# A change to a kernel

A Trainium2 kernel in raw Bass for eight cores. Each change is traced through the code before it is run; then its result is given, and at the end why.

## The inputs

From the reference program:

~~~python
kernel_name = 'mk_seq_preln_d1_jaxref_1024_35d2e1'
def setup_inputs(seed: int = 0):
    np.random.seed(seed)
    _w = jnp.asarray
    def _L0_attn_setup():
        import jax, jax.numpy as jnp
        import numpy as np
        EMBED = 1024
        N_HEAD = 16
        HEAD_DIM = EMBED // N_HEAD
        key = jax.random.key(seed)
        ks = jax.random.split(key, 9)
        def xavier(k, shape, fan_in, fan_out):
            bound = float(np.sqrt(6.0 / (fan_in + fan_out)))
            return jax.random.uniform(k, shape, jnp.float32, -bound, bound)
        x = jax.random.normal(ks[0], (4, 2048, EMBED), jnp.float32)
        wq = xavier(ks[1], (N_HEAD, EMBED, HEAD_DIM), EMBED, HEAD_DIM)
        wk = xavier(ks[2], (N_HEAD, EMBED, HEAD_DIM), EMBED, HEAD_DIM)
        wv = xavier(ks[3], (N_HEAD, EMBED, HEAD_DIM), EMBED, HEAD_DIM)
        bq = jnp.zeros((N_HEAD, 1, HEAD_DIM), jnp.float32)
        bk = jnp.zeros((N_HEAD, 1, HEAD_DIM), jnp.float32)
        bv = jnp.zeros((N_HEAD, 1, HEAD_DIM), jnp.float32)
        bnd = 1.0 / float(np.sqrt(EMBED))
        wo = jax.random.uniform(ks[4], (EMBED, EMBED), jnp.float32, -bnd, bnd)
        bo = jax.random.uniform(ks[5], (EMBED,), jnp.float32, -bnd, bnd)
        return {'x': x, 'wq': wq, 'bq': bq, 'wk': wk, 'bk': bk, 'wv': wv, 'bv': bv, 'wo': wo, 'bo': bo}
    _L0_attn_in = _L0_attn_setup()
    def _L0_ffn_setup():
        import jax, jax.numpy as jnp
        import numpy as np
        D_IN, D_HID = (1024, 4096)
        def _ternary(key, shape):
            return jax.random.randint(key, shape, -1, 2).astype(jnp.float32)
        def _tlin(x, w, s):
            return jnp.einsum('bsi,oi->bso', x, w) * s
        key = jax.random.key(seed)
        ks = jax.random.split(key, 12)
        inv = lambda fan: 1.0 / np.sqrt(fan).astype(np.float32)
        return {'x': jax.random.normal(ks[0], (4, 2048, D_IN), dtype=jnp.float32), 'w1_w': _ternary(ks[1], (D_HID, D_IN)), 'w1_s': jax.random.uniform(ks[2], (D_HID,), dtype=jnp.float32) * inv(D_IN), 'w2_w': _ternary(ks[3], (D_HID, D_IN)), 'w2_s': jax.random.uniform(ks[4], (D_HID,), dtype=jnp.float32) * inv(D_IN), 'h1_w': _ternary(ks[5], (D_HID, D_HID)), 'h1_s': jax.random.uniform(ks[6], (D_HID,), dtype=jnp.float32) * inv(D_HID), 'h2_w': _ternary(ks[7], (D_HID, D_HID)), 'h2_s': jax.random.uniform(ks[8], (D_HID,), dtype=jnp.float32) * inv(D_HID), 'w3_w': _ternary(ks[9], (D_IN, D_HID)), 'w3_s': jax.random.uniform(ks[10], (D_IN,), dtype=jnp.float32) * inv(D_HID)}
    _L0_ffn_in = _L0_ffn_setup()
    _d = {
        "L0_attn_x": _L0_attn_in["x"],
        "L0_attn_wq": _L0_attn_in["wq"],
        "L0_attn_bq": _L0_attn_in["bq"],
        "L0_attn_wk": _L0_attn_in["wk"],
        "L0_attn_bk": _L0_attn_in["bk"],
        "L0_attn_wv": _L0_attn_in["wv"],
        "L0_attn_bv": _L0_attn_in["bv"],
        "L0_attn_wo": _L0_attn_in["wo"],
        "L0_attn_bo": _L0_attn_in["bo"],
        "L0_ffn_w1_w": _L0_ffn_in["w1_w"],
        "L0_ffn_w1_s": _L0_ffn_in["w1_s"],
        "L0_ffn_w2_w": _L0_ffn_in["w2_w"],
        "L0_ffn_w2_s": _L0_ffn_in["w2_s"],
        "L0_ffn_h1_w": _L0_ffn_in["h1_w"],
        "L0_ffn_h1_s": _L0_ffn_in["h1_s"],
        "L0_ffn_h2_w": _L0_ffn_in["h2_w"],
        "L0_ffn_h2_s": _L0_ffn_in["h2_s"],
        "L0_ffn_w3_w": _L0_ffn_in["w3_w"],
        "L0_ffn_w3_s": _L0_ffn_in["w3_s"],
    }
    _x0 = _d["L0_attn_x"]
    _d["L0_attn_x"] = jax.random.normal(jax.random.fold_in(jax.random.key(seed), 1), (8, 2048, 1024), dtype=_x0.dtype)
    del _x0
    return _d
~~~

## The kernel

This version passes the check below. Parts that the changes do not touch are left out, as marked.

~~~python
import itertools
import numpy as np
from contextlib import ExitStack
import concourse.bass as bass
import concourse.mybir as mybir
from concourse.bass_utils import run_bass_kernel_spmd
F32 = mybir.dt.float32
BF16 = mybir.dt.bfloat16
AF = mybir.ActivationFunctionType
ALU = mybir.AluOpType
AX = mybir.AxisListType
B, S, D, H, E, HID = 8, 2048, 1024, 16, 64, 4096
KD = D // 128
KH = HID // 128
NPAIR = H // 2
TC = S // 128
# ... lines 17 to 19 left out
ARENA_SIZE = 211968
NBOTH = 5
UNITS = ([(j, h) for j in range(NBOTH) for h in range(2)] + [(j, 0) for j in range(NBOTH, 8)]
         + [(j, 1) for j in range(NBOTH, 8)])
BLOCKS = [(j, 2 * h + b) for j, h in UNITS for b in range(2)]
NB = len(BLOCKS)
NS = NB * TC
# ... lines 27 to 32 stand in the diff
def side_items():
    out = []
    def window(a, b, *part):
        out.extend((x, a, b) for x in part)
    for j in range(1, 8):
        both = j <= NBOTH
        window(KSTEP * (j - 1), KSTEP * j - 4,
               *([("q", j - 1, 1)] if both else []), ("k", j, 0),
               *([("nq", j - 1, 1)] if both else []), ("k", j, 1), ("nk", j, 0), ("q", j, 0),
               ("nk", j, 1), *([("v", 2 * j - 2), ("v", 2 * j - 1)] if j <= 4 else []), ("nq", j, 0))
    window(7 * KSTEP, OSTART - 10, ("q", NBOTH, 1))
# ... lines 44 to 53 stand in the diff
    jobs, users, left, came = {}, {}, {}, {}
    def job(name, eng, us, after, prio, lag):
        jobs[name] = (eng, us, prio, lag)
        left[name] = len(after)
        came[name] = 0.0
        for a in after:
            users.setdefault(a, []).append(name)
    for c in range(TC):
        g = [i for i, (a, b) in enumerate(GROUPS) if a <= c < b][0]
        job(("x", c), "in", 0.0, [], 0, 0.0)
        job(("bn", c), "DVE", 1.6, [("x", c)], (2, c), 0.1)
# ... lines 65 to 68 left out
        job(("kv", c), "DVE", 0.7, [("v", c)], (3, c), 0.1)
    job(("wv", 0), "in", 0.0, [], 0, 0.0)
    for g, (a, b) in enumerate(GROUPS):
        job(("ve", g), "DVE", 0.2, [("bn", b - 1)], (1, g), 0.1)
        job(("rw", g), "ACT", 0.5, [("ve", g)], (0, g), 0.1)
        job(("nw", g), "DVE", 1.35, [("rw", g)], (0, g), 0.1)
    for x, (w, blk) in enumerate((("k", 0), ("q", 0), ("k", 1), ("q", 1), ("k", 2), ("k", 3))):
        after = [("kt", 4 * blk + 3)] + ([("kq", x - 1 if x == 5 else x - 2)] if x >= 2 else [])
        job(("qk", x), "PE", 1.74, after, (2 if x < 5 else 0, x), 0.2)
        job(("kq", x), "ACT", 0.7, [("qk", x)], (2 if x < 5 else 0, x), 0.1)
    for x, need in enumerate((("kq", 3), ("kq", 3), ("kq", 5))):
        job(("sq", x), "DVE", 0.75, [need] + ([("nm", 0)] if x == 2 else []), (2, 20 + x) if x < 2 else (0, 20), 0.1)
        job(("nm", x), "PE", 0.43, [("sq", x)] + ([("fm", x - 1)] if x else [("kq", 4)]), (1, x), 0.2)
        job(("fm", x), "DVE", 1.5, [("nm", x)], (2, 30 + x) if x < 2 else (0, 30), 0.1)
    soon = [(LANDS[n[1]] if n[0] == "x" else LANDS[TC] if n[0] == "wv" else 0.0, n) for n in jobs if not left[n]]
    ready = {"PE": [], "ACT": [], "DVE": []}
# ... lines 85 to 89 left out
    while ("fm", 2) not in begun:
        for t, n in sorted(y for y in soon if y[0] <= now + 1e-9):
            soon.remove((t, n))
            if jobs[n][0] == "in":
                for u in users[n]:
                    left[u] -= 1
                    if not left[u]:
                        soon.append((now, u))
                continue
            ready[jobs[n][0]].append(n)
# ... lines 100 to 136 left out
def timetable(side, norms, late_values):
# ... lines 138 to 140 left out
    def job(name, eng, us, after, prio, lag=None):
        after = [a for a in after if a is not None]
        eng_of[name], took[name], left[name], rank[name] = eng, us, len(after), prio
        late[name] = {"PE": 0.27, "ACT": 0.08, "DVE": 0.1, "SP": 2.3}[eng] if lag is None else lag
        users.setdefault(name, [])
        for a in after:
            users.setdefault(a, []).append(name)
    for c in late_values:
        job(("vs", c, 0), "PE", 1.75, [("vk", c - 2)] if c - 2 in late_values else [], (1, -50.0 + c))
        job(("vk", c), "DVE", 0.7, [("vs", c, 0)], (0, 0))
    for it in range(NS):
        I, c = divmod(it, TC)
        j, qb = BLOCKS[I]
        h = qb // 2
        after = [("E", it - 2) if it >= 2 else None]
        if it % 32 == 0 and (j or h):
            after += [("F", at[("q", j, h)])] + ([("F", at[("k", j, 1)])] if j and not h else [])
        job(("S", it), "PE", 0.216, after, (0, 0))
        after = [("S", it)] + ([("V", it - NPB, 0), ("V", it - NPB, 1)] if it >= NPB else [])
        if it % 32 == 0:
            after += [("M", x) for x in (norms.index(("nq", j, h)), norms.index(("nk", j, 1))) if x >= 3]
        job(("E", it), "ACT", 1.1, after, (1, it))
        after = [("E", it)] + ([("C", I - 1)] if c == 0 and I else [])
        if I == 0 and c in late_values:
            after += [("vk", c)]
        if c == 0 and j == 4 and h == 0:
            after += [("F", at[("v", 7)])]
        for o in range(2):
            job(("V", it, o), "PE", 0.216, after, (1, it + VLAG))
        if c == TC - 1 and I < NB - 1:
            job(("C", I), "DVE", 1.4, [("V", it, 0), ("V", it, 1), ("D", I - 2) if I >= 2 else None], (0, 0))
            job(("DR", I), "SP", 1.1, [("C", I), ("RC", I - 1) if I else None], (0, it), 4.5)
            job(("RC", I), "DVE", 0.25, [("DR", I)], (1, 0))
            job(("DB", I), "SP", 4.5, [("RC", I), ("D", I - 1) if I else None], (0, it), 6.5)
            job(("D", I), "DVE", 1.4, [("DB", I)], (2, 0))
    total, done = {}, {}
    for x, a, b in side:
        total[a] = total.get(a, 0) + 2 * rounds_of(x) + 6
    for x, (item, a, b) in enumerate(side):
        kind, nr = item[0], rounds_of(item)
        free = ("F", x - 1) if x else None
        want = done.get(a, 0)
        done[a] = want + 2 * nr + 6
        if kind == "l":
            job(("R", x, 0), "PE", 1.0, [free, ("ST", KD - 1)], (1, a))
            job(("F", x), "DVE", 2.2, [("R", x, 0)], (1, 0))
            job(("VA", item[1]), "DVE", 1.0, [("F", x)], (1, 0))
            continue
        for r in range(2 * nr):
# ... lines 190 to 195 stand in the diff
        last = [("R", x, 2 * nr - 1)]
        if kind in ("q", "k"):
            n = norms.index(("n" + kind,) + item[1:])
            job(("F", x), "DVE", 1.3, last, (1, 0))
# ... lines 200 to 205 stand in the diff
            job(("M", n), "DVE", 0.5, [("F", x)], (1, 0))
        else:
            m = item[1]
            job(("F", x), "DVE", 1.5, last + ([("ST", m - 1)] if m else []), (1, 0))
            job(("ST", m), "DVE", 4.2 if m else 2.8, [("F", x)], (3, 0))
            for y in (2 * m, 2 * m + 1):
                job(("X", y), "SP", 0.6, [("F", x)], (1, y), 4.0)
    for y in range(16):
        job(("A", y), "DVE", 1.4, [("RS", 0)], (4, y))
    job(("RT", 0), "ACT", 2.4, [("VA", 0), ("VA", 1)], (0, 0), 0.2)
    job(("RS", 0), "DVE", 4.8, [("RT", 0)], (1, 0))
    engines = ("PE", "ACT", "DVE", "SP")
# ... lines 218 to 226 left out
    while n_left:
        for t, n in [y for y in soon if y[0] <= now + 1e-9]:
            soon.remove((t, n))
            if n in gate:
                held.add(n)
            else:
                ready[eng_of[n]].append(n)
        moved = False
        for e in engines:
            while ready[e] and busy[e] <= now + 1e-9:
# ... lines 237 to 247 left out
                else:
                    steps[e][step["PE" if e == "PE" else "ACT"]].append(pick)
# ... lines 250 to 275 left out
def build_nc():
# ... lines 277 to 282 left out
    wo_d = nc.dram_tensor("wo", [128, 8192], F32, kind="ExternalInput").ap()
# ... lines 284 to 305 left out
    bo_sb = nc.alloc_sbuf_tensor("bo_sb", [128, 8], F32)[:]
# ... lines 307 to 321 left out
    xres = at("xres", 131072, 2048, F32)
# ... lines 323 to 343 left out
    bqs = at("bqs", 177152, 8, F32)
# ... lines 345 to 373 left out
    with es:
# ... lines 375 to 383 left out
        idx_of = {it_: x for x, it_ in enumerate(items)}
        norms = [("nq", 0, 0), ("nk", 0, 0), ("nk", 0, 1)] + [x for x in items if x[0] in ("nq", "nk")]
        norm_no = {x: i for i, x in enumerate(norms)}
        pf_before = [sum(1 for y in items[:x] if y[0] != "o") for x in range(len(items) + 1)]
# ... lines 388 to 390 left out
        for p in itertools.chain(*steps["PE"]):
            if p[0] == "V":
                seen[p[1]] = seen.get(p[1], 0) + 1
# ... lines 394 to 398 left out
        done_at, used_at, sent_at = {}, {}, {}
        for it, jobs in enumerate(steps["DVE"]):
            for p in jobs:
                if p[0] == "F":
# ... lines 403 to 407 left out
        for it, jobs in enumerate(steps["SP"]):
            for p in jobs:
                if p[0] == "DB":
                    sent_at[p[1]] = it
        def quiet_block(free, used):
            y = min(I for I in sent_at if sent_at[I] >= free)
# ... lines 414 to 419 left out
        def wkey(w, j, h):
            return ("q4", j) if w == "q" and h == 1 and NBOTH <= j <= 6 else (w, j)
# ... lines 422 to 424 left out
        def vbase(c, j):
            return (((j // 4) * TC + c) * 4 + j % 4) * 192
        def v_out(c, grp):
            o = vbase(c, 4 * grp)
            return v_sb[:, o:o + 768].rearrange("p (j t e) -> p j t e", t=3, e=64)[:, :, 0:3:2, :]
        def x2p(b, m):
            if b < 2:
                return x2a[b][:, m * 512:(m + 1) * 512]
# ... lines 433 to 439 stand in the diff
                   "xr0", "xr1", "xr2", "xr3", "x2e", "st0", "st1", "va", "lnx", "rl", "xn0",
                   "wp", "sqa", "l1", "l1r", "ln1", "acc1", "va1", "rl1", "sa1",
                   "xe0", "xe1", "xe2", "xe3", "xe4", "xe5", "xe6", "xe7"):
            sem[nm] = es.enter_context(nc.semaphore("a_" + nm))
        NP = 16
        NP3 = KD // 2
        worder = [m for i in range(NP) for m in (i, i + NP)]
# ... lines 447 to 450 left out
        for hf in range(2):
            stages.append(("w12", hf, dict(cur), list(free), None, None))
            for lay in ("h1", "h2"):
                nxt = {"B11": free[0], "B22": free[1], "T1": cur["T1"], "T3": cur["T3"],
                       "T4": cur["T4"], "T6": cur["B22"], "T7": cur["B11"]}
                stages.append((lay, hf, dict(cur), list(free), nxt, g0))
# ... lines 457 to 459 left out
            stages.append(("w3", hf, dict(cur), list(free), None, g0))
# ... lines 461 to 481 left out
        def landed(p, name):
# ... lines 483 to 500 left out
        with nc.psum_tensor("ps_f", [128, 4096], F32) as ps_f:
            def bank(g, name):
                o = (g % 2) * 2048 + {"Y": 0, "Z": 1, "X": 2, "W": 3}[name] * 512
                return ps_f[:, o:o + 512]
            def half(c, which):
                o = (c % 2) * 2048 + which * 1024
                return ps_f[:, o:o + 1024]
            def pbank(b):
# ... lines 509 to 525 stand in the diff
                                ).then_inc(sem[landed], 16)
                @blk.gpsimd
                def _(g):
                    def load_w(w, j):
                        b, val = wbuf[(w, j)]
                        src = (wk_d if w == "k" else wq_d)[:, j * 1024:(j + 1) * 1024]
                        g.dma_start(wqk[:, b * 1024:(b + 1) * 1024], src).then_inc(sem["wb%d" % b], 16)
# ... lines 533 to 547 left out
                    loads = []
                    for w, j, b in wloads[4:]:
                        u = last_user(*content[b])
                        first_use = min(used_at[x] for x, y in enumerate(items)
                                        if y[0] in ("q", "k") and wkey(*y) == (w, j))
                        y = quiet_block(done_at[u - 1], first_use) if u else None
                        loads.append((done_at[u - 1] if u else -1, w, j, u, y))
                        content[b] = (w, j)
                    v_done = done_at[idx_of[("v", 7)]]
# ... lines 557 to 562 stand in the diff
                            g.wait_ge(sem["pd"], idx_of[("v", 7)] + 1)
# ... lines 564 to 569 stand in the diff
                            g.wait_ge(sem["dc"], 32 * (y + 1))
# ... lines 571 to 586 stand in the diff
                    def load_x(c):
                        if c >= 8:
                            sy.wait_ge(sem["xt"], c - 7)
                        sy.dma_start(xin(c), xtm_d[c]).then_inc(sem["x%d" % (c % 8)], 16)
                    load_x(0)
                    load_x(1)
                    sy.dma_start(bqs, bq_d).then_inc(sem["bqk"], 16)
# ... lines 594 to 597 left out
                    for c in range(8, TC):
                        load_x(c)
                    for dst, src in ((ones_f, ones_c), (bo_sb, bo_d), (s1_sb, s1_d), (s2_sb, s2_d),
# ... lines 601 to 608 left out
                    def den_rep(I):
# ... lines 610 to 613 left out
                        if I >= 1:
                            sy.wait_ge(sem["ml"], 2 * I)
# ... lines 616 to 619 left out
                    def store_x2(m, b):
                        sy.wait_ge(sem["x2e"], 2 * m + b + 1)
                        sy.dma_start(x2hbm[:, m * S + b * 512: m * S + (b + 1) * 512],
                                     x2p(b, m)).then_inc(sem["st0"], 16)
# ... lines 624 to 633 left out
                    for x in range(16):
                        b, m = 2 + x // 8, x % 8
                        sy.wait_ge(sem["x2e"], 16 + x + 1)
                        sy.dma_start(x2hbm[:, m * S + b * 512: m * S + (b + 1) * 512],
                                     x2p(b, m)).then_inc(sem["st1"], 16)
                @blk.tensor
                def _(t):
# ... lines 641 to 668 left out
                    def v_chunk(c):
                        t.wait_ge(sem["te"], c + 1)
                        t.wait_ge(sem["wv0"], 16)
# ... lines 672 to 703 left out
                    def scores(it):
                        I, c = it // TC, it % TC
                        j, qb = blocks[I]
                        if it == 0:
                            t.wait_ge(sem["qe"], 6)
                            t.wait_ge(sem["te"], TC)
                        elif it % 32 == 0:
                            need = [("q", j, qb // 2)] + ([("k", j, 1)] if j else [])
                            t.wait_ge(sem["pf"], max(pf_before[idx_of[y] + 1] for y in need))
# ... lines 713 to 724 left out
                    def values(a, o):
                        I, c = a // TC, a % TC
                        j, qb = blocks[I]
                        n = val["n"]
                        if o != val["way"]:
                            t.wait_ge(sem["rnd"], n)
                        t.wait_ge(sem["exp"], a + 1)
                        if a == 0:
                            t.wait_ge(sem["rd"], 3)
                            t.wait_ge(sem["vone"], 1)
# ... lines 735 to 738 left out
                        if c == 0 and j == 4:
                            t.wait_ge(sem["vone"], 2)
                            t.wait_ge(sem["pf"], pf_before[idx_of[("v", 7)] + 1])
                        ins = None
                        for p0 in (0, 64):
                            hh = (p0 // 64) ^ o
                            v0 = vbase(c, j) + hh * 64
                            ins = t.matmul(
                                pbank(4 + hh), v_sb[p0:p0 + 64, v0:v0 + 128],
                                pbuf[p0:p0 + 64, (a % NPB) * 1024 + hh * 512:(a % NPB) * 1024 + (hh + 1) * 512],
                                start=(n == 32 * I), stop=(n == 32 * I + 31))
                        ins.then_inc(sem["rnd"], 1)
                        val["way"], val["n"] = o, n + 1
                    def banks_free(x):
                        if x == 0:
                            t.wait_ge(sem["vev"], TC)
                        elif items[x - 1][0] == "o":
                            t.wait_ge(sem["x2e"], 2 * items[x - 1][1] + 2)
                        else:
                            t.wait_ge(sem["pf"], pf_before[x])
                    def side_operands(item, u, p0, k):
                        kind = item[0]
                        if kind in ("q", "k"):
                            b, val = wbuf[wkey(*item)]
                            h = item[2]
                            return (wqk[p0:p0 + 64, b * 1024 + k * 128: b * 1024 + (k + 1) * 128],
                                    xnh[h][p0:p0 + 64, k * 1024 + u * 512: k * 1024 + (u + 1) * 512])
                        if kind == "v":
                            c = 2 * item[1] + u
# ... lines 768 to 775 stand in the diff
                                q2buf[norm_no[item] % 2][p0:p0 + 64, u * 512:(u + 1) * 512])
                    def side_round(x, r):
                        item = items[x]
                        kind = item[0]
                        if kind == "l":
                            banks_free(x)
                            t.wait_ge(sem["acc1"], 2 * (item[1] + 1))
                            t.wait_ge(sem["cst"], 16 * 7)
                            t.matmul(pbank(6), ones_f, lnacc[0][:, item[1] * 1024: item[1] * 1024 + 512],
                                     start=True, stop=True)
# ... lines 786 to 792 stand in the diff
                                b, val = wbuf[wkey(*item)]
# ... lines 794 to 801 stand in the diff
                        second = r >= nr
                        if r == nr:
                            t.wait_ge(sem["ab"], x + 1)
                        k = r % nr
                        ins = None
                        for p0 in (0, 64):
                            u = (p0 // 64) ^ (1 if second else 0)
                            lhs, rhs = side_operands(item, u, p0, k)
                            ins = t.matmul(pbank(6 + u), lhs, rhs, start=(k == 0 and not second),
                                           stop=(k == nr - 1 and second))
                        if r == nr - 1:
                            ins.then_inc(sem["ab"], 1)
                        elif r == 2 * nr - 1:
# ... lines 815 to 825 left out
                def _(sc):
# ... lines 827 to 844 left out
                    def keep_qk(x):
                        w, blk_ = qk0[x]
                        sc.wait_ge(sem["bqs"], 2)
                        sc.wait_ge(sem["qp"], x + 1)
                        sc.activation((q_sb if w == "q" else k_sb)[:, blk_ * 512:(blk_ + 1) * 512],
                                      pbank(qk0_bank[x]), AF.Identity, scale=QS,
                                      bias=(bqs if w == "q" else bks)[:, 0:1]).then_inc(sem["qe"], 1)
# ... lines 852 to 860 left out
                    for it in range(NS):
# ... lines 862 to 864 left out
                        if it >= NPB:
                            sc.wait_ge(sem["rnd"], rounds_until[it - NPB])
# ... lines 867 to 877 left out
                def ln_mean_var(v, h, b, p0, p1, done_sem):
# ... lines 879 to 883 left out
                    v.scalar_tensor_tensor(vb, p1, 1.0 / D, vb, ALU.mult, ALU.subtract).then_inc(done_sem, 1)
# ... lines 885 to 896 left out
                def _(v):
                    vones = v_sb.rearrange("p (s t e) -> p s t e", t=3, e=64)
                    v.memset(vones[:, 0:64, 1, :], 1.0).then_inc(sem["vone"], 1)
# ... lines 900 to 935 left out
                    def squares(y):
                        x = norm_no[y]
                        kind, j, h = y
                        if x >= 5:
                            v.wait_ge(sem["pd"], idx_of[norms[x - 2]] + 1)
# ... lines 941 to 944 left out
                    def guard(y):
# ... lines 946 to 948 left out
                            v.tensor_max(kmx[:, j:j + 1], nmx[:, norm_no[("nk", j, 0)]:norm_no[("nk", j, 0)] + 1],
                                         nmx[:, x:x + 1]).then_inc(sem["km"], 1)
                        for hq in range(2):
                            xq, xk = norm_no[("nq", j, hq)], norm_no[("nk", j, 1)]
                            if max(xq, xk) == x:
                                u = units.index((j, hq))
                                v.wait_ge(sem["km"], j + 1)
                                v.tensor_scalar(cneg[:, u:u + 1], nmx[:, xq:xq + 1], kmx[:, j:j + 1], -0.505,
                                                ALU.add, ALU.mult).then_inc(sem["cn"], 1)
# ... lines 958 to 962 left out
                    for kind, x in first["DVE"]:
# ... lines 964 to 967 left out
                        elif kind == "nw":
                            newton(x)
                            if x == 0:
                                v.wait_ge(sem["bqk"], 32)
                                v.tensor_scalar_mul(bqs, bqs, QS).then_inc(sem["bqs"], 1)
                                v.tensor_scalar_mul(bks, bks, QS).then_inc(sem["bqs"], 1)
# ... lines 974 to 982 left out
                    v.memset(vones[:, 64:128, 1, :], 1.0).then_inc(sem["vone"], 1)
                    def keep_block(I):
                        v.wait_ge(sem["rnd"], 2 * TC * (I + 1))
                        if I >= 2:
                            v.wait_ge(sem["ml"], 2 * (I - 1))
                        v.tensor_copy(sE[I % 2], pbank(4)).then_inc(sem["ev"], 1)
                        v.tensor_copy(sO[I % 2], pbank(5)).then_inc(sem["ev"], 1)
# ... lines 990 to 992 left out
                    def divide(I):
# ... lines 994 to 996 left out
                        v.tensor_mul(q_sb[0:64, o:o + 512], sE[I % 2][0:64, :], rb[0:64, :]).then_inc(sem["ml"], 1)
                        v.tensor_mul(q_sb[64:128, o:o + 512], sO[I % 2][64:128, :], rb[64:128, :]).then_inc(sem["ml"], 1)
                    def finish(x):
                        item = items[x]
                        kind = item[0]
                        v.wait_ge(sem["pd"], x + 1)
                        if kind in ("q", "k"):
                            kind, j, h = item
                            dst, bias = (q_sb, bqs) if kind == "q" else (k_sb, bks)
                            o = j * S + h * 1024
                            v.tensor_scalar(dst[:, o:o + 1024], ps_f[:, 3072:4096], QS, bias[:, j:j + 1],
                                            ALU.mult, ALU.add).then_inc(sem["pf"], 1)
                        elif kind == "v":
                            ins = None
                            for u in range(2):
                                ins = v.tensor_add(
                                    v_out(2 * item[1] + u, 1),
# ... lines 1014 to 1026 stand in the diff
                            v.reduce_max(nmx[:, norm_no[item]:norm_no[item] + 1], ps_f[:, 3072:4096], axis=AX.X
                                         ).then_inc(sem["pf"], 1)
                    def x2_sums(m):
                        for b in range(2):
                            v.wait_ge(sem["x2e"], 2 * m + b + 1)
                            sa = lnacc[0][:, b * 1024: b * 1024 + 512]
                            qa = lnacc[0][:, b * 1024 + 512: b * 1024 + 1024]
                            if m == 0:
                                vop(v, "tensor_copy", sa, x2p(b, m))
                                vop(v, "tensor_mul", qa, x2p(b, m), x2p(b, m))
                                continue
                            tmp = lnm[0][:, b * 512:(b + 1) * 512]
                            vop(v, "tensor_mul", tmp, x2p(b, m), x2p(b, m))
                            v.wait_ge(s_v, n["v"])
                            if m < KD - 1:
                                vop(v, "tensor_add", sa, sa, x2p(b, m))
                                vop(v, "tensor_add", qa, qa, tmp)
                            else:
                                v.tensor_add(sa, sa, x2p(b, m)).then_inc(sem["acc1"], 1)
                                v.tensor_add(qa, qa, tmp).then_inc(sem["acc1"], 1)
                    v.wait_ge(sem["cst"], 16 * 7)
                    for it in range(NS):
                        for kind, y in steps["DVE"][it]:
# ... lines 1050 to 1055 left out
                            elif kind == "D":
                                divide(y)
                            elif kind == "F":
                                finish(y)
                            elif kind == "Q":
                                made = (norms[y][0][1],) + norms[y][1:]
                                v.wait_ge(sem["pf"], pf_before[idx_of[made] + 1])
                                squares(norms[y])
                            elif kind == "M":
                                v.wait_ge(sem["pf"], pf_before[idx_of[norms[y]] + 1])
# ... lines 1066 to 1068 left out
                            elif kind == "VA":
                                v.wait_ge(sem["pf"], pf_before[idx_of[("l", y)] + 1])
# ... lines 1071 to 1080 left out
                    def unit(x):
                        b, m = 2 + x // 8, x % 8
                        res, landed, loads = xres_slot(16 + x)
                        v.wait_ge(sem["wp"], x + 1)
                        v.wait_ge(sem[landed], 16 * loads)
                        v.scalar_tensor_tensor(x2p(b, m), pbank(unit_bank(x)), bo_sb[:, m:m + 1], res,
                                               ALU.add, ALU.add).then_inc(sem["x2e"], 1)
# ... lines 1088 to 1110 left out
                def _(sc):
                    for x in range(16):
                        b, m = 2 + x // 8, x % 8
                        sc.wait_ge(sem["x2e"], 16 + x + 1)
                        if x >= 2:
                            sc.wait_ge(sem["acc1"], 4 + x - 1)
                        if x == 0:
                            sc.wait_ge(sem["rnd"], 2 * NS)
# ... lines 1119 to 1128 left out
                def _(t):
# ... lines 1130 to 1139 left out
                    t.wait_ge(sem["pf"], pf_before[len(items)])
                    t.wait_ge(sem["ml"], 2 * (NB - 1))
                    for x in range(8):
                        if x == 2:
                            t.wait_ge(sem["ev"], 2 * NB)
                        elif x >= 4:
                            t.wait_ge(sem["x2e"], 16 + x - 3)
# ... lines 1147 to 1150 left out
                    t.wait_ge(sem["ml"], 2 * NB)
                    for x in range(8, 12):
                        project(x, NPAIR - 1, NPAIR)
                    for x in range(12, 16):
                        t.wait_ge(sem["x2e"], 16 + x - 7)
                        project(x, 0, NPAIR)
                @blk.gpsimd
                def _(g):
# ... lines 1159 to 1194 left out
                    def unit_sum(x):
                        b, m = x // 8, x % 8
                        sa = lnacc[1][:, b * 1024: b * 1024 + 512]
                        g.wait_ge(sem["x2e"], 16 + x + 1)
                        if m >= 1:
                            g.wait_ge(sem["sa1"], x)
                            g.tensor_add(sa, sa, x2p(2 + b, m)).then_inc(sem["sa1"], 1)
                        else:
                            g.tensor_copy(sa, x2p(2 + b, m)).then_inc(sem["sa1"], 1)
                    for hf in range(2):
# ... lines 1205 to 1213 left out
                        if hf == 0:
                            for x in range(6):
                                unit_sum(x)
                            g.wait_ge(sem["rnd"], 2 * NS)
                            g.wait_ge(sem["ml"], 2 * (NB - 1))
# ... lines 1219 to 1228 left out
                        for q in range(4, 4 * NP):
# ... lines 1230 to 1234 left out
                            elif 32 <= q < 40 and q % 2 == 0:
                                if q == 32 and hf == 0:
                                    g.wait_ge(sem["x2e"], 32)
# ... lines 1238 to 1246 left out
                def _(sy):
                    sy.wait_ge(sem["ln1"], 16)
                    sy.dma_start(xn1d, mats[8]).then_inc(sem["xsp"], 16)
                    for lay, hf, mi, fr, nxt, gb in stages:
# ... lines 1251 to 1268 left out
                        elif lay == "w3":
                            xo = fr[1]
                            pieces = (("12", 0, 1), ("21", 1, 0), ("22", 1, 1), ("11", 0, 0))
                            def load_x2(i, w, r, nn):
                                o = (i + r * NP3) * S + hf * 1024 + nn * 512
                                p = (2 * r + nn) * 512
                                sy.dma_start(x2r[xo][:, p:p + 512], x2hbm[:, o:o + 512]
                                             ).then_inc(sem["xr" + w], 16)
# ... lines 1277 to 1297 left out
                def _(t):
# ... lines 1299 to 1308 left out
                    for lay, hf, mi, fr, nxt, gb in stages:
                        if lay == "w12":
                            for q in range(2 * NP):
                                c = hf * 2 * NP + q
                                if hf == 0 and q == 0:
                                    t.wait_ge(sem["xn0"], 16)
                                    t.wait_ge(sem["x2e"], 16 + 12)
                                elif hf == 0 and q == 1:
                                    t.wait_ge(sem["x2e"], 32)
# ... lines 1318 to 1325 left out
                                for second in range(2):
# ... lines 1327 to 1330 left out
                                    elif c == 0 and second:
                                        t.wait_ge(sem["x2e"], 16 + 14)
# ... lines 1333 to 1348 left out
                        for i in range(np_):
# ... lines 1350 to 1377 left out
                            t.wait_ge(sem["top%d" % (g % 2)], landed(g, "top"))
# ... lines 1379 to 1382 left out
                            t.wait_ge(sem["bot%d" % (g % 2)], landed(g, "bot"))
# ... lines 1384 to 1397 left out
                def _(sc):
                    sc.wait_ge(sem["ml"], 2 * NB)
# ... lines 1400 to 1459 left out
                def _(v):
                    def wait_top(g):
                        v.wait_ge(sem["top%d" % (g % 2)], landed(g, "top"))
                    def wait_bot(g):
                        v.wait_ge(sem["bot%d" % (g % 2)], landed(g, "bot"))
# ... lines 1465 to 1484 left out
                    for lay, hf, mi, fr, nxt, gb in stages:
                        if lay == "w12":
                            for q in range(2 * NP):
# ... lines 1488 to 1515 left out
                                if hf == 0 and q == 0:
                                    v.wait_ge(sem["l1"], 1)
                                    ln_mean_var(v, 1, 0, pbank(6), pbank(7), sem["l1r"])
                                elif hf == 0 and q == 1:
                                    v.wait_ge(sem["l1"], 2)
                                    ln_mean_var(v, 1, 1, pbank(2), pbank(3), sem["l1r"])
# ... lines 1522 to 1549 left out
                        for i in range(np_):
# ... lines 1551 to 1573 left out
                            if lay == "w3":
# ... lines 1575 to 1579 left out
                                v.scalar_tensor_tensor(
                                    ostg[xo][:, 512:1024], bank(g, "Y"), s3_sb[:, i:i + 1],
                                    x2r[xo][:, 512:1024], ALU.mult, ALU.add).then_inc(sem["b12"], 1)
# ... lines 1583 to 1586 left out
                                v.scalar_tensor_tensor(
                                    ostg[xo][:, 1024:1536], bank(g, "Z"),
                                    s3_sb[:, i + NP3:i + NP3 + 1],
                                    x2r[xo][:, 1024:1536], ALU.mult, ALU.add).then_inc(sem["b21"], 1)
# ... lines 1591 to 1607 left out
                            if lay == "w3":
# ... lines 1609 to 1612 left out
                                v.scalar_tensor_tensor(
                                    ostg[xo][:, 1536:2048], c2buf, s3_sb[:, i + NP3:i + NP3 + 1],
                                    x2r[xo][:, 1536:2048], ALU.mult, ALU.add).then_inc(sem["b22"], 1)
# ... lines 1616 to 1625 left out
                            if lay == "w3":
# ... lines 1627 to 1630 left out
                                v.scalar_tensor_tensor(
                                    ostg[xo][:, 0:512], c1buf, s3_sb[:, i:i + 1],
                                    x2r[xo][:, 0:512], ALU.mult, ALU.add).then_inc(sem["b11"], 1)
# ... lines 1634 to 1648 left out
def kernel(**inputs):
# ... lines 1650 to 1699 left out
    res = run_bass_kernel_spmd(nc, in_maps, core_ids=list(range(B)))
# ... lines 1701 to 1705 left out
~~~

## The check

Each version is built for the chip and then run in the instruction-level simulator with its race detector on. The run must end, and the outputs must be finite and agree with the reference within bounds. A version can fail by a data race, a semaphore race, a deadlock, NaN or inf, wrong values, a read of memory that it has not written, or a refusal by the build. The simulator fills memory that was never written with NaN and refuses most reads of bytes that still belong to an earlier tile. The race detector takes semaphore waits and drains, with what follows from them, as order. Queue order serves between TensorE's matmuls and transposes, except in the row-tile case below; on another engine it does not order a compute instruction's write after an earlier compute instruction's read, whatever the distance. It also counts as data races, when nothing orders them, two engines on one PSUM bank and 32-partition quadrant, reads included; two matmuls from different row tiles of one tiling mode into one bank and quadrant; and two Pool instructions in which different Q7 cores both read or both write the same 16 partitions, the cores being counted from each operand's start partition. A wait on an engine's compute instruction covers its earlier compute instructions. Most reads of SBUF or PSUM bytes last written under another tensor's name are refused, padding included.

## Change 1, to the kernel above

~~~diff
--- before.py
+++ after.py
@@ -27,6 +27,7 @@
 NPB = 8
 KSTEP = 60
 OSTART = 32 * (8 + NBOTH) + 12
+OASTART = 380
 VLAG = 4
 VRUN = 4
 TURN = 0.3
@@ -44,10 +45,11 @@
     for j in range(NBOTH, 7):
         window(7 * KSTEP, OSTART - 10, ("q", j + 1, 1), ("nq", j, 1))
     window(7 * KSTEP, OSTART - 10, ("nq", 7, 1))
-    window(OSTART, OSTART + 56, *[("o", m) for m in range(KD)], ("l", 0), ("l", 1))
+    window(OASTART, OSTART - 10, *[("oa", m) for m in range(KD)])
+    window(OSTART, OSTART + 40, *[("o", m) for m in range(KD)], ("l", 0), ("l", 1))
     return out
 def rounds_of(item):
-    return 1 if item[0] in ("nk", "nq") else KD
+    return {"nk": 1, "nq": 1, "oa": NBOTH, "o": NPAIR - NBOTH}.get(item[0], KD)
 GROUPS = tuple((a, a + 2) for a in range(0, TC, 2))
 LANDS = (7, 9, 11, 13, 16, 18.5, 21, 23, 25.5, 28, 33, 36, 38.5, 41, 43.5, 46, 37)
 def input_order():
@@ -190,6 +192,8 @@
             after = ([free] if x else [("vk", c) for c in late_values]) if r == 0 else [("R", x, r - 1)] if r == nr else []
             if kind in ("nk", "nq") and r == 0:
                 after += [("Q", norms.index(item))]
+            if kind == "oa" and r == 0:
+                after += [("D", 4 * NBOTH - 3)]
             if kind == "o" and r == 0:
                 after += [("D", 2 * (8 + NBOTH) - 1)]
             job(("R", x, r), "PE", 0.216, after, (1, a + (b - a) * (want + r + 3) / total[a]))
@@ -200,6 +204,8 @@
             job(("Q", n), "DVE", 0.75, [("F", x)] + ([("R", at[norms[n - 2]], 1)] if n >= 5 else []), (2, 0))
         elif kind == "v":
             job(("F", x), "DVE", 1.4, last, (1, 0))
+        elif kind == "oa":
+            job(("F", x), "DVE", 1.5, last, (1, 0))
         elif kind in ("nq", "nk"):
             n = norms.index(item)
             job(("F", x), "DVE", 1.3, last, (1, 0))
@@ -433,7 +439,7 @@
             return x2b[2 * (b - 2) + m // 4][:, (m % 4) * 512:(m % 4 + 1) * 512]
         sem = {}
         for nm in ("x0", "x1", "x2", "x3", "x4", "x5", "x6", "x7", "bqk", "bv", "cst", "id", "on",
-                   "wv0", "wv1", "wo", "wb0", "wb1", "wb2", "wb3", "vone", "bqs",
+                   "wv0", "wv1", "wo", "xa", "wb0", "wb1", "wb2", "wb3", "vone", "bqs",
                    "bst", "bag", "ve", "lnl", "rt", "nw", "ap", "xt", "t", "te", "qp", "qe", "vp", "vev",
                    "sq", "n", "rd", "km", "cn",
                    "scx", "exp", "rnd", "ev", "pd", "ab", "pf", "da", "rc", "db", "dc", "ml",
@@ -509,17 +515,15 @@
                 return ps_f[:, b * 512:(b + 1) * 512]
             with nc.Block() as blk:
                 def xres_slot(x):
-                    if x < 16 or 24 <= x < 28:
-                        return xres[:, (x % 4) * 512:(x % 4 + 1) * 512], "xr%d" % (x % 4), (x if x < 16 else x - 8) // 4 + 1
+                    if x < 16:
+                        return x2p(x % 2, x // 2), "xa", 16
+                    if 24 <= x < 28:
+                        return xres[:, (x % 4) * 512:(x % 4 + 1) * 512], "xr%d" % (x % 4), 1
                     i = x - 16 if x < 24 else x - 28
                     return xearly[:, i * 512:(i + 1) * 512], "xe%d" % i, 1 if x < 24 else 2
                 def xres_load(g, x):
                     b, m = (x % 2, x // 2) if x < 16 else (2 + (x - 16) // 8, x % 8)
-                    if 4 <= x < 16:
-                        g.wait_ge(sem["x2e"], x - 3)
-                    elif 24 <= x < 28:
-                        g.wait_ge(sem["x2e"], x - 11)
-                    elif x >= 28:
+                    if x >= 28:
                         g.wait_ge(sem["x2e"], x - 11)
                     dst, landed, _ = xres_slot(x)
                     g.dma_start(dst, xst[:, m * S + b * 512: m * S + (b + 1) * 512]
@@ -557,6 +561,9 @@
                     first_wo = min(I for I in sent_at if sent_at[I] >= v_done)
                     for p in range(8):
                         loads.append((sent_at[first_wo + p], "o", p, 0, first_wo + p))
+                    for x in range(16):
+                        y = 4 * 4 + x // 2
+                        loads.append((sent_at[y], "x", x, 0, y))
                     loads.sort(key=lambda y: y[0])
                     for at_, w, j, u, y in loads:
                         if w == "o" and j == 0:
@@ -564,6 +571,9 @@
                             g.wait_ge(sem["vp"], TC)
                         elif u:
                             g.wait_ge(sem["pd"], u)
+                        elif w == "x":
+                            if j == 0:
+                                g.wait_ge(sem["rnd"], 2 * TC * 16)
                         elif w != "o":
                             g.wait_ge(sem["qp"], 6)
                         if y is not None:
@@ -571,16 +581,14 @@
                         if w == "o":
                             g.dma_start(wo_sb[:, j * 1024:(j + 1) * 1024], wo_d[:, j * 1024:(j + 1) * 1024]
                                         ).then_inc(sem["wo"], 16)
+                        elif w == "x":
+                            xres_load(g, j)
                         else:
                             load_w(w, j)
                     g.wait_ge(sem["pd"], idx_of[("q", 7, 1)] + 1)
-                    for x in range(4):
-                        xres_load(g, x)
-                    for x in range(16, 24):
+                    for x in range(16, 28):
                         if x % 2 == 0:
                             g.wait_ge(sem["dc"], 32 * (23 + (x - 16) // 2 - 1))
-                        xres_load(g, x)
-                    for x in itertools.chain(range(4, 16), range(24, 28)):
                         xres_load(g, x)
                 @blk.sync
                 def _(sy):
@@ -768,8 +776,9 @@
                             return (xnh[c // 8][p0:p0 + 64, k * 1024 + (c % 8) * 128:
                                                 k * 1024 + (c % 8 + 1) * 128],
                                     wv_sb[p0:p0 + 64, k * 1024 + 512: k * 1024 + 1024])
-                        if kind == "o":
+                        if kind in ("oa", "o"):
                             m = item[1]
+                            k += NBOTH if kind == "o" else 0
                             return (wo_sb[p0:p0 + 64, m * 1024 + k * 128: m * 1024 + (k + 1) * 128],
                                     q_sb[p0:p0 + 64, k * S + u * 512: k * S + (u + 1) * 512])
                         return (ones_bf[p0:p0 + 64, :],
@@ -786,7 +795,7 @@
                             t.matmul(pbank(7), ones_f, lnacc[0][:, item[1] * 1024 + 512: item[1] * 1024 + 1024],
                                      start=True, stop=True).then_inc(sem["pd"], 1)
                             return
-                        nr = 1 if kind in ("nq", "nk") else KD
+                        nr = rounds_of(item)
                         if r == 0:
                             banks_free(x)
                             if kind in ("q", "k"):
@@ -794,8 +803,10 @@
                                 t.wait_ge(sem["wb%d" % b], val)
                             elif kind == "v":
                                 t.wait_ge(sem["wv1"], 16)
+                            elif kind == "oa":
+                                t.wait_ge(sem["wo"], 16 * 8)
+                                t.wait_ge(sem["ml"], 2 * (4 * NBOTH - 2))
                             elif kind == "o":
-                                t.wait_ge(sem["wo"], 16 * 8)
                                 t.wait_ge(sem["ml"], 4 * (8 + NBOTH))
                             else:
                                 t.wait_ge(sem["sq"], norm_no[item] + 1)
@@ -1014,13 +1025,19 @@
                                     pbank(6 + u).rearrange("p (j t e) -> p j t e", t=2, e=64),
                                     bvrep_sb[:, 512:1024].rearrange("p (j t e) -> p j t e", t=2, e=64))
                             ins.then_inc(sem["pf"], 1)
+                        elif kind == "oa":
+                            m = item[1]
+                            if m == 0:
+                                v.wait_ge(sem["xa"], 16 * 16)
+                            v.scalar_tensor_tensor(x2p(0, m), pbank(6), bo_sb[:, m:m + 1], x2p(0, m),
+                                                   ALU.add, ALU.add)
+                            v.scalar_tensor_tensor(x2p(1, m), pbank(7), bo_sb[:, m:m + 1], x2p(1, m),
+                                                   ALU.add, ALU.add).then_inc(sem["pf"], 1)
                         elif kind == "o":
                             m = item[1]
+                            v.wait_ge(sem["pf"], pf_before[idx_of[("oa", m)] + 1])
                             for b in range(2):
-                                res, landed, loads = xres_slot(2 * m + b)
-                                v.wait_ge(sem[landed], 16 * loads)
-                                v.scalar_tensor_tensor(x2p(b, m), pbank(6 + b), bo_sb[:, m:m + 1], res,
-                                                       ALU.add, ALU.add).then_inc(sem["x2e"], 1)
+                                v.tensor_add(x2p(b, m), pbank(6 + b), x2p(b, m)).then_inc(sem["x2e"], 1)
                         elif kind == "l":
                             ln_mean_var(v, 0, item[1], pbank(6), pbank(7), sem["pf"])
                         else:
~~~

### Trace

Step 1. The diff in order.
- Constants and side list: `OASTART = 380`; eight ("oa", m) items go ahead of the ("o", m) items. `rounds_of` gives 5 for oa and 3 for o.
- Timetable: the first oa round depends on ("D", 17). ("F", x) for oa is a 1.5 us DVE job.
- A new semaphore "xa".
- `xres_slot`/`xres_load`: residuals 0..15 land in x2p. 24..27 stay in xres with count 1, and their waits on "x2e" are gone.
- Pool queue: sixteen "x" loads join `loads`, gated on "rnd" and "dc". The tail now loads 16..27.
- PE: `side_operands`, `nr` and the waits for oa and o.
- DVE `finish`: oa adds product, bias and residual in place in x2p. o adds the rest and raises "x2e".

Step 2. Are the contraction ranges and their waits right? `UNITS` has j = 0..4 with both halves (10 units), then 5, 6, 7 at h=0, then 5, 6, 7 at h=1: 16 units, NB = 32, NS = 512. oa reads k = 0..4 at columns u*512, u = 0, 1, so only h=0. The last such block is (4, 1), index 17. Each `divide` raises "ml" twice, and `2 * (4 * NBOTH - 2)` = 36 is the end of block 17. o reads k = 5..7 at h=0, whose last block is 25, and `4 * (8 + NBOTH)` = 52 covers it. The wait on "wo" moved to oa, which precedes o on PE. These counts hold.

Step 3. Do the banks and counters agree? `pf_before` counts every item except "o", and oa raises "pf" once, on its second operation. `banks_free` after oa therefore waits "pf", and after o waits "x2e" 2m+2. o still raises "x2e" sixteen times in all. In PE, `nr = rounds_of(item)` gives 5 and 3, so k = r % nr, "ab" and the stop flag follow. The accumulation starts at k=0 of each item: `k == 0 and not second` uses the outer k, and `k += NBOTH` changes only the helper's local. Closed.

Step 4. Is the in-place addition ordered? oa writes x2p(0, m), then x2p(1, m) with the "pf" increment. o waits `pf_before[idx_of[("oa", m)] + 1]`, and a wait on an engine's compute instruction covers its earlier compute instructions. Each operation has one PSUM tensor input and one SBUF input, which the Trainium skill's PSUM page allows (at most one tensor input from PSUM). Closed.

Step 5. Is x2p free when the loads land? The Pool queue waits "rnd" 512, the end of the values of blocks 0..15, so pairs 0..3 are finished with k and v. Where x2a lies is in lines left out. The bytes it shares cannot be named, and this stays open without a finding.

Step 6. Slots 24..27: xres is now used by these four only, so count 1 is right. They still follow the wait on "pd" for ("q", 7, 1). xearly is unchanged.

Step 7. Can the wait for all sixteen residuals form a cycle? The DVE lines are `if m == 0:` and `v.wait_ge(sem["xa"], 16 * 16)`. The Pool side sets `y = 4 * 4 + x // 2`, so x = 0, 1 have y = 16, x = 8 has 20, and x = 14, 15 have y = 23. Before those loads Pool executes `g.wait_ge(sem["dc"], 32 * (y + 1))`, that is dc >= 768. Loads 14 and 15 therefore start only when the rows of block 23 have been sent.

In the timetable, ("DB", 23) needs ("RC", 23), which needs ("DR", 23), which needs ("C", 23). RC and C are DVE jobs. DVE executes `finish` in queue order, so if `finish(("oa", 0))` stands before RC of block 23, DVE waits for xa, Pool waits for dc, SP waits for RC, and RC sits behind DVE's wait.

Does the timetable know this edge? oa gets only `after += [("D", 4 * NBOTH - 3)]`. Its F gets only `last`, with nothing about the "x" loads or DB 23. The order is left to timing.

Step 8. When is F of ("oa", 0) placed? Block 23 ends with it = 383. V(383) has rank 383 + VLAG = 387, so C(23) comes near it 388. DR costs 1.1 us with lag 4.5, so RC(23) is near it 393..395 at 1.1 us per exponential.

oa round ranks run from 380 + 38*3/128 = 380.9 to 383.6 at r = 9, ahead of the V jobs around it 380. D(17), after it 287, is long done. What remains is `free`, the end of ("nq", 7, 1).

Step 9. When do the preceding items end? Rounds: j = 1..4 have 104 each, j = 5 has 72, j = 6 and 7 have 54 each, and the three late q with norms have 54. Their windows pace j = 1..4 to about it 236. At the roughly 1.7 rounds per iteration of those windows, the remaining 234 take until about it 375. Is the window at 7 * KSTEP = 420 a hard lower bound? It cannot be: S(416) needs ("q", 5, 1), so the rank only orders.

A second sign is the Pool tail. It waits "pd" for ("q", 7, 1) and then paces loads 16.. by dc 32*22, 32*23 and on, which only makes sense if that item ends near block 22.

So the ten rounds of ("oa", 0) end near it 384, and its F is ready on DVE about ten iterations before RC(23). F has rank (1, 0), the same as RC, and is taken when ready. The omitted scheduler lines could move this, since turns of row way cost 0.3 us each, so the order is likely rather than certain.

Step 10. Could SP or Pool escape the cycle? `den_rep` and the DB transfers for block 23 cannot precede the reciprocal. The x loads are one in-order Pool queue, and "xa" reaches 256 only with x = 15. No partial wait exists for m = 0, although oa(0) needs just x = 0 and 1. If F of oa(0) precedes RC(23), nothing releases DVE.

Step 11. Remaining: weight loads share the Pool queue with the x loads, but the sort by `at_` puts them in the order of their triggers, and the x load with y = 16 is first issued after sent_at[16]. "rnd" 512 is met by then, because DB(16) follows block 16. No second cycle appears there.

Step 12. Weighing. Arithmetic, counts and in-place order hold. The open place is where x2a lies (a race if something outlives block 15). The main fault is the unmodelled edge from DB(23) to the DVE's finish of ("oa", 0): full residual arrival needs DVE work that the timetable probably puts later on the same queue. The forecast is a deadlock, with a pass if the side work runs late enough to place that finish after RC(23).

Verdict before the run: it deadlocks (chance of passing: 40 in 100).

### Result

The version deadlocked.

~~~text
DeadlockException: Deadlock detected!
simulate(): machine quiescent with 5 timeline(s) still parked — deadlock:
  Core 0: SP waits for DVE, DVE waits for PL, PL waits for SP.
  Core 0: SP is stuck at I-543 (EventSemaphore, just before kernel.py:619): a_rc (Sem151) is 23 and must be >= 24. DVE I-10390 (Reciprocal, kernel.py:1003) would add 1, but comes 4 instructions after I-10386, where DVE is stuck; 8 more instructions would add to it.
  Core 0: DVE is stuck at I-10386 (EventSemaphore, just before kernel.py:1032): a_xa (Sem117) is 224 and must be >= 256. PL I-230 (DMACopy, kernel.py:529) would add 16, but comes 1 instruction after I-229, where PL is stuck; 1 more instruction would add to it.
  Core 0: PL is stuck at I-229 (EventSemaphore, just before kernel.py:529): a_dc (Sem153) is 736 and must be >= 768. SP I-548 (DMACopy, kernel.py:624) would add 16, but comes 5 instructions after I-543, where SP is stuck; 17 more instructions would add to it.
  Core 0: PE is stuck at I-6488 (EventSemaphore, just before kernel.py:821): a_pf (Sem149) is 66 and must be >= 67. DVE I-10388 (TensorScalarPtr, kernel.py:1034) would add 1, but comes 2 instructions after I-10386, where DVE is stuck; 9 more instructions would add to it.
  Core 0: ACT is stuck at I-9280 (EventSemaphore, just before kernel.py:879): a_scx (Sem143) is 392 and must be >= 393. PE I-6501 (Matmult, kernel.py:726) would add 1, but comes 13 instructions after I-6488, where PE is stuck; 119 more instructions would add to it.
~~~

## Trying a fix

Step 7 found this fault. DVE holds at a_xa 224, short of 256; Pool holds load 14 at a_dc 736, short of 768; SP needs a_rc 24 from the DVE. Four loads per block end at block 19, which ("D", 19) orders before oa.

~~~diff
--- before.py
+++ after.py
@@ -194,5 +194,5 @@
                 after += [("Q", norms.index(item))]
             if kind == "oa" and r == 0:
-                after += [("D", 4 * NBOTH - 3)]
+                after += [("D", 4 * NBOTH - 1)]
             if kind == "o" and r == 0:
                 after += [("D", 2 * (8 + NBOTH) - 1)]
@@ -563,5 +563,5 @@
                         loads.append((sent_at[first_wo + p], "o", p, 0, first_wo + p))
                     for x in range(16):
-                        y = 4 * 4 + x // 2
+                        y = 4 * 4 + x // 4
                         loads.append((sent_at[y], "x", x, 0, y))
                     loads.sort(key=lambda y: y[0])
~~~

All sixteen loads now need at most dc 640, and the timetable places the first oa round after ("D", 19), so no DVE work behind `finish(("oa", 0))` is needed to fill xa. The wait on rnd 512 still guards the destination. The new dependency should already be met near iteration 380. What remains is a race over the bytes of x2a, whose place is left out, or a later fault that the deadlock hid. Chance of passing: 80 in 100.

The patched version passed the check.

The run confirms that no deadlock or reported race remains, though the patched version was not run on a chip. The patch cures the fault; neither hunk was tested alone. It gives up the spacing of two loads per block, and oa may not start before `("D", 19)`. Change 1 also moved `t.wait_ge(sem["wo"], 16 * 8)` to oa, whose last load is gated on block `first_wo + 7`, with no printed timetable edge.

## Why change 1 failed

The rule that decides the case is that in-order queues whose waits form a circle never move; it comes from the code and the message. A wait put on one queue must be reachable without anything that stands behind it there. Before the change these lines were safe: the residual loads of the o items, at the tail of the Pool queue, stood behind waits for `dc` 800 at most (block 24), the timetable put the first o round after `("D", 25)`, and the o items waited for their own slot only, not for all sixteen. A chip would hang too: the hang page of the Trainium skill names unsatisfiable semaphore waits (not run).

The trace in hindsight. The decisive step was 7, which wrote the cycle; steps 8 and 9 placed the finish of oa 0 before the reciprocal of block 23, by an estimate over scheduler lines left out, and the message confirms that order. The numbers recount: 36 and 52 for `ml`, 512 for `rnd`, 234 remaining rounds, ranks 380.9 to 383.6, y of 16, 20 and 23. The order in step 9 held, but its time of it 384 and its margin of about ten iterations are not confirmed: the reciprocal stands only 4 instructions behind the wait on the DVE queue, and PE meets its own wait for the same finish with `scx` already at 392. Step 5's open doubt, where x2a lies, rested on left-out lines; the patched version keeps the same `rnd` gate and the race detector reports nothing on those bytes, though the lines that place x2a are not printed and the version was not run on a chip.

To carry over. When a change makes an engine wait for loads that another queue issues only after later progress, follow the last load's gate back to the waiting engine, and check that no instruction it needs stands behind that wait in the queue.
